# A change to a kernel

A Trainium2 kernel in raw Bass. Each change is traced through the code before it is run; then its result is given, and at the end why.

## The inputs

From the reference program:

~~~python
kernel_name = 'mk_seq_postln_d1_jaxref_r8_41af75'
~~~

The reference program's inputs, by name, type and shape:

~~~text
L0_attn_hidden_states: float32 [8, 512, 128]
L0_attn_W_in: float32 [512, 128]
L0_attn_conv_w: float32 [256, 4]
L0_attn_conv_b: float32 [256]
L0_attn_log_dt: float32 [256]
L0_attn_log_A_real: float32 [256, 8]
L0_attn_A_imag: float32 [256, 8]
L0_attn_C_re: float32 [256, 8]
L0_attn_C_im: float32 [256, 8]
L0_attn_D: float32 [256]
L0_attn_W_out: float32 [128, 256]
L0_ffn_gate_w: float32 [8, 128]
L0_ffn_gate_b: float32 [8]
L0_ffn_expert_bias: float32 [8]
L0_ffn_w1: float32 [8, 128, 512]
L0_ffn_b1: float32 [8, 512]
L0_ffn_w2: float32 [8, 512, 128]
L0_ffn_b2: float32 [8, 128]
~~~

## The kernel

This version passes the check below. Parts that the changes do not touch are left out, as marked.

~~~python
import math
from contextlib import ExitStack
import numpy as np
import concourse.bass as bass
from concourse import mybir
F32 = mybir.dt.float32
I32 = mybir.dt.int32
U32 = mybir.dt.uint32
ALU = mybir.AluOpType
ACT = mybir.ActivationFunctionType
AX = mybir.AxisListType
P = 128
BATCH, SEQ, DM = 8, 512, 128
CHAN, STATES, TAPS = 256, 8, 4
EXPERTS, DFF = 8, 512
TOKENS = BATCH * SEQ
CHUNK = P
CHUNKS = SEQ // CHUNK
TILES = TOKENS // P
PAIRS = TILES // 2
GH = 8
STRIPS, STRIP = 4, 32
PAIR = GH // STRIPS
GROUPS = CHAN // GH
LAGS = CHUNKS - 1
SCOLS = LAGS * BATCH
KLEN = CHUNK + 1
KROW = 2 * CHUNK
BLOCKS = TILES + EXPERTS - 1
# ... lines 30 to 35 left out
KINDS = EXPERTS + 1
MANY = 1000.0
EARLY_QUADS = 5
EARLY_BLOCKS = 12
assert EARLY_BLOCKS <= 4 * EARLY_QUADS - (EXPERTS - 1) and EARLY_BLOCKS % 4 == 0
QUADS = TILES // 4
ROW = DM + 4
TOKEN_COL = DM
NO_TOKEN = 1 << 17
FCH = DFF // P
EPS = 1e-5
MAGIC = float(1.5 * 2 ** 23)
TWO_PI = 6.2831850
QUARTER = float(math.pi / 2)
TURN = float(1.0 / (2.0 * math.pi))
T_SLOTS = 8
LAG_ORDER = (3, 1, 2)
X_BANKS, Z_BANKS = (0, 1, 4, 5), (2, 3, 6, 7)
# ... lines 54 to 59 stand in the diff
    if not isinstance(count, int) or count > 0:
        engine.wait_ge(semaphore, count)
def wait_apart(engine, semaphore, count):
    if not isinstance(count, int) or count > 0:
        engine.wait_ge(semaphore, count)
        engine.nop(nofuse=True)
def build(nc, hidden_t, w_in_t, conv_w, conv_b, states, d_skip, w_out, gate_w_t,
# ... lines 67 to 69 left out
    toeplitz = bass.AP(kext.tensor, 0, [[1, P], [KROW, CHAN], [1, CHUNK]])
# ... lines 71 to 73 left out
    with ctx:
        def sb(name, shape, dt=F32):
            return ctx.enter_context(nc.sbuf_tensor(name, shape, dt))
        def sem(name):
            return ctx.enter_context(nc.semaphore(name))
        banks = ctx.enter_context(nc.psum_tensor("banks", [P, 8 * 512], F32))
        bank = [banks[:, i * 512:(i + 1) * 512] for i in range(8)]
        def backwards(i, at, count):
            return bass.AP(banks[:, :].tensor, i * 512 + at, [[8 * 512, P], [CHUNK, count], [-1, CHUNK]])
        X = sb("X", [P, CHAN, TILES])
        Z = sb("Z", [P, CHAN, TILES])
        BR = sb("BR", [P, 3 * 4096])
        CR = sb("CR", [P, GROUPS * KLEN])
        TR = sb("TR", [P, T_SLOTS * GH * CHUNK])
        RE = sb("RE", [P, 4096 + 3840])
        RW, EN = RE[:, 0:4096], RE[:, 4096:]
# ... lines 90 to 98 left out
        XT = sb("XT", [P, A_BATCH, XPAD + SEQ])
# ... lines 100 to 102 left out
        BC = Wx[:, :, :].rearrange("p t c -> p (t c)").rearrange("p (k m c) -> p k m c", k=2, m=4)
# ... lines 104 to 119 left out
        ident = sb("ident", [P, P])
        LATE = 2048 + 384
        before = Win[:, 2 * GH * SCOLS:]
        ones = EN[:, 2048:2176]
        w_out_d = cbias[:, :]
        centre = sb("centre", [P, DM + EXPERTS])
        Wo = Wx[:, :, :].rearrange("p t c -> p (t c)")[:, 0:2 * (DM + EXPERTS)].rearrange("p (j c) -> p j c", j=2)
        gwT = sb("gwT", [P, EXPERTS])
        gbias = sb("gbias", [P, 3, EXPERTS])
        XG = EN[:, 2816:3328].rearrange("p (k h t) -> p k h t", k=2, h=GH)
        YT = EN[:, 3328:3840].rearrange("p (k c) -> p k c", k=2)
        GT = RW[:, 0:2048].rearrange("p (s k c) -> p s k c", s=2, k=4)
        square = RW[:, 2048:2048 + DM]
# ... lines 133 to 137 left out
        LG = EN[:, 3712:3744].rearrange("p (k e) -> p k e", k=4)
        first = EN[:, 3744:3776].rearrange("p (k e) -> p k e", k=4)
        top = EN[:, 3776:3784].rearrange("p (i k) -> p i k", i=2)
        def late(at, shape, dt=F32):
            view = CR[:, LATE + 768 + at:LATE + 768 + at + shape]
            return view if dt == F32 else view.bitcast(dt)
        pos = late(216, 4 * X1_RING, U32).rearrange("p (s k) -> p s k", s=X1_RING)
# ... lines 145 to 151 stand in the diff
        base = EN[:, 2624:2624 + KINDS]
        bexpf = late(136, BLOCKS + 1)
        bexp = late(176, BLOCKS + 1, I32)
        cnt = late(400, 6 * KINDS).rearrange("p (i e) -> p i e", e=KINDS)
# ... lines 156 to 163 stand in the diff
        B1 = BR[:, 8192:8192 + EXPERTS * FCH]
        B2 = CR[:, 0:1024].rearrange("p (e d) -> p e d", e=EXPERTS)
        rows_home = X[:, :, :].rearrange("p c t -> p (c t)")
        XS = rows_home[:, 0:ROWS_RING * ROW].rearrange("p (s c) -> p s c", s=ROWS_RING)
        F = rows_home[:, 2048:2048 + OUT_RING * DM].rearrange("p (s c) -> p s c", s=OUT_RING)
        stage_home = Z[:, :, :].rearrange("p t c -> p (t c)")
        WS = stage_home[:, 0:STAGE_RING * DFF].rearrange("p (s c) -> p s c", s=STAGE_RING)
        HT = stage_home[:, 2048:2048 + DEEP * DFF].rearrange("p (s c) -> p s c", s=DEEP)
        XsT = stage_home[:, 4096:4096 + DEEP * P].rearrange("p (s c) -> p s c", s=DEEP)
        est = stage_home[:, 4608:4608 + DEEP * 6].rearrange("p (s c) -> p s c", s=DEEP)
        emv = stage_home[:, 4640:4640 + DEEP * 2].rearrange("p (s c) -> p s c", s=DEEP)
        esd = stage_home[:, 4648:4648 + DEEP]
        ers = stage_home[:, 4652:4652 + DEEP]
        x_pairs = X[:, :, :].rearrange("p c (h j b) -> p c h j b", h=2, b=BATCH)
# ... lines 178 to 196 left out
        s_vstep = sem("vector_step")
# ... lines 198 to 239 left out
        s_sq = sem("squares_summed")
        s_sqrt = sem("root_table_loaded")
        s_sd = sem("deviation_ready")
        s_rs = sem("scale_ready")
        s_x1 = sem("x1_ready")
        s_lg = sem("logits_ready")
        s_top = sem("maxima_ready")
        s_empty = sem("empty_rows_ready")
# ... lines 248 to 253 stand in the diff
        s_first = sem("block_rows_ready")
# ... lines 255 to 260 stand in the diff
        s_ext = sem("slots_t_copied")
        s_up = sem("hidden_summed")
        s_ws = [sem(f"first_weights_staged{k}") for k in range(STAGE_RING)]
        s_b1 = sem("first_biases_loaded")
        s_ht = sem("hidden_ready")
        s_dn = sem("expert_out_summed")
        s_f1 = sem("residual_added_to_block")
# ... lines 268 to 277 left out
        def block_of(step, behind):
            n = step - behind
            return n if 0 <= n < BLOCKS else None
        def table_values(engine, which, n, last):
            return nc.values_load_multi_w_load_instructions(
                which[0:1, n:n + 4], engines=[engine.engine], min_val=0, max_val=last,
                skip_runtime_bounds_check_because="the table is counted on the chip and clamped to its range")[1]
# ... lines 285 to 295 left out
        def stage_weights(queue, n, e):
            wait_past(queue, s_up, n - (STAGE_RING - 1))
            queue.dma_start(WS[:, n % STAGE_RING, :], w1.rearrange("e d f -> (e d) f")[bass.ds(e * P, P), :])\
                 .then_inc(s_ws[n % STAGE_RING], 16)
# ... lines 300 to 304 left out
        def _(sp):
            sp.dma_start(prm[:, :, :], states).then_inc(s_params, 16)
            sp.dma_start(cw_row[:, :], conv_w.rearrange("t c -> (t c)").unsqueeze(0)).then_inc(s_cw, 16)
            for b in range(2, A_BATCH):
                load_batch(sp, b)
            sp.dma_start(cbias[:, :], conv_b.to_broadcast([P, CHAN])).then_inc(s_cb, 16)
            sp.dma_start(dskip[:, :], d_skip).then_inc(s_late, 16)
            sp.dma_start(gwT[:, :], gate_w_t).then_inc(s_late, 16)
            sp.dma_start(gbias[:, 0, :], gate_b.to_broadcast([P, EXPERTS])).then_inc(s_late, 16)
            sp.dma_start(gbias[:, 1, :], expert_bias.to_broadcast([P, EXPERTS])).then_inc(s_late, 16)
# ... lines 315 to 326 left out
            for b in range(A_BATCH, BATCH):
# ... lines 328 to 330 left out
                sp.dma_start(rows_of[:, filled:filled + turns, :],
                             empties.unsqueeze(1).to_broadcast([P, turns, FILL_ROWS * ROW])).then_inc(s_fill, 16)
# ... lines 333 to 337 left out
            def load_toeplitz(r, k):
# ... lines 339 to 341 left out
                sp.dma_start(Tring[:, k, :, :], toeplitz[:, bass.ds(group * GH, GH), :]).then_inc(s_t[k], 16)
# ... lines 343 to 350 left out
            sp.dma_start(B1, b1).then_inc(s_b1, 16)
            sp.dma_start(W2.rearrange("p e q -> p (e q)"), w2).then_inc(s_ew, 16)
            sp.dma_start(B2.rearrange("p e d -> p (e d)"), b2.to_broadcast([P, EXPERTS * DM])).then_inc(s_ew, 16)
            for n in range(QUADS - A_BATCH):
                sp.wait_ge(s_o, n * 4 + 4)
                load_batch(sp, n)
            last_row = EMPTY_ROW
            def load_slots(n, row):
                slot, turn = n % ROWS_RING, n // ROWS_RING
                if turn:
                    old = n - ROWS_RING
# ... lines 362 to 367 stand in the diff
            for n in range(EARLY_QUADS):
                sp.wait_ge(s_sc[(n + A_BATCH) % BATCH], 64)
            for n in range(4):
                load_slots(n, rows[n])
            for g in range(4, BLOCKS, 4):
                if g == EARLY_BLOCKS:
                    sp.wait_ge(s_be2, 2)
                    sp.wait_ge(s_first, 2)
                    for n in range(EARLY_QUADS, QUADS):
                        sp.wait_ge(s_sc[(n + A_BATCH) % BATCH], 64)
                rows = table_values(sp, first_row, g, last_row)
                experts = table_values(sp, bexp, g, EXPERTS - 1)
                for k in range(min(4, BLOCKS - g)):
                    load_slots(g + k, rows[k])
                    stage_weights(sp, g + k, experts[k])
            for k in range(OUT_RING):
                sp.wait_ge(s_out[k], 16 * ((BLOCKS - 1 - k) // OUT_RING + 1))
        @block.gpsimd
        def _(pool):
            nc.gpsimd.memset(XT[:, :, 0:XPAD], 0.0).then_inc(s_pad, 1)
            nc.gpsimd.iota(jrow[:, :], [[1, KLEN]], base=0, channel_multiplier=0, allow_small_or_imprecise_dtypes=True)
            nc.gpsimd.iota(tau[:, :], [[CHUNK, LAGS]], base=CHUNK - 1, channel_multiplier=-1,
# ... lines 390 to 396 left out
            nc.gpsimd.affine_select(out=mask16[:, :], in_=mask16[:, :], compare_op=ALU.is_ge, fill=0.0, base=0,
                                    pattern=[[-STRIP // 2, 2], [-STRIP, STRIPS], [-STATES, PAIR]], channel_multiplier=1).then_inc(s_pstep, 1)
            pool.wait_ge(s_pstep, 3)
            nc.gpsimd.affine_select(out=mask16[:, :], in_=mask16[:, :], compare_op=ALU.is_ge, fill=0.0, base=STATES - 1,
                                    pattern=[[STRIP // 2, 2], [STRIP, STRIPS], [STATES, PAIR]], channel_multiplier=-1).then_inc(s_pstep, 1)
            pool.wait_ge(s_pstep, 4)
            nc.gpsimd.tensor_tensor(mask8[:, :], mask16[:, 0:GH], mask16[:, GH:2 * GH], ALU.add).then_inc(s_const, 1)
# ... lines 404 to 409 left out
            nc.gpsimd.affine_select(out=ident[:, :], in_=ident[:, :], compare_op=ALU.is_equal, fill=0.0, base=0,
                                    pattern=[[-1, P]], channel_multiplier=1).then_inc(s_const, 1)
            def group_tables(r, k):
# ... lines 413 to 416 left out
                nc.gpsimd.tensor_tensor(
                    BC[:, k, 0:LAGS, :].rearrange("p m (s r n) -> p (m s) r n", s=STRIPS, r=2),
                    Btab[:, :, :, :, :, one].rearrange("p m s r n g -> p (m s) r (n g)"),
                    falls.unsqueeze(2).to_broadcast([P, LAGS * STRIPS, 2, PAIR * STATES]), ALU.mult).then_inc(s_bc, 1)
            pool.wait_ge(s_c, 2)
            nc.gpsimd.memset(ones, 1.0)
            nc.gpsimd.iota(erow, [[-1, EXPERTS]], base=EXPERTS, channel_multiplier=0, allow_small_or_imprecise_dtypes=True)
            def up_or_down(view, first_up, step_up, first_down, step_down):
                pairs = view.rearrange("p (q r) -> p r q", r=2)
                for r, at, step in ((0, first_up, step_up), (1, first_down, step_down)):
                    nc.gpsimd.iota(pairs[:, r, :], [[step, EXPERTS // 2]], base=at, channel_multiplier=0,
                                   allow_small_or_imprecise_dtypes=True)
            up_or_down(ebase, 0, REGION, 1 - REGION, -REGION)
            up_or_down(free_row, 0, REGION, 1 - REGION, -REGION)
            up_or_down(base[:, 0:EXPERTS], 0, REGION, REGION - P, REGION)
            up_or_down(back[:, 0:EXPERTS], -P, 0, P, 0)
            nc.gpsimd.memset(base[:, EXPERTS:], float(EMPTY_ROW))
            nc.gpsimd.memset(back[:, EXPERTS:], 0.0)
            nc.gpsimd.memset(row_steps[:, :, EXPERTS:], 0.0)
            for r, step in ((0, P), (1, -P)):
                nc.gpsimd.iota(row_steps[:, :, 0:EXPERTS].rearrange("p b (q r) -> p r b q", r=2)[:, r, :, :],
                               [[step, BLOCKS + 1], [0, EXPERTS // 2]], base=0, channel_multiplier=0,
# ... lines 439 to 447 stand in the diff
            for k in range(2):
                group_tables(0, k)
            with pool.Fori(1, GROUPS // 2) as r:
                for k in range(2):
                    group_tables(r, k)
            def dispatch(s):
                at = quad_of(s, 0)
                if at:
                    n, slot, batch = at
                    wait_apart(pool, s_pos, n + 1)
                    wait_apart(pool, s_x1, n + 1)
                    if n == 0:
                        pool.wait_ge(s_rconst, 1)
                        pool.wait_ge(s_fill, 16 * len(FILLS))
                    for k in range(4):
# ... lines 463 to 468 stand in the diff
            nc.gpsimd.iota(x1_tokens[:, :, TOKEN_COL].bitcast(U32), [[P, TILES]], base=0, channel_multiplier=1)\
              .then_inc(s_rconst, 1)
            for s in range(QUADS):
                dispatch(s)
            for n in range(BLOCKS):
                slot = n % OUT_RING
                wait_apart(pool, s_f7, n + 1)
                pool.indirect_dma_start(
                    out_rows, bass.IndirectOffsetOnAxis(XS[:, n % ROWS_RING, TOKEN_COL:TOKEN_COL + 1].bitcast(U32), 0),
                    F[:, slot, :], None, bounds_check=TOKENS - 1, oob_is_err=False).then_inc(s_out[slot], 16)
        @block.scalar
        def _(act):
# ... lines 481 to 490 left out
            def c_decay(groups):
                for g in groups:
                    last = nc.scalar.activation(Ctab[:, g, :], jrow[:, :], ACT.Exp, scale=sm[:, AR, g:g + 1])
                last.then_inc(s_ce, 1)
# ... lines 495 to 499 left out
            def keep_z(i, k):
                n = i * 4 + k
                act.wait_ge(s_a, n + 1)
                nc.scalar.activation(z_pairs[:, :, k % 2, :, bass.ds(i * 2 + k // 2, 1)].rearrange("p c j b -> p j (c b)"),
                                     bank[Z_BANKS[k]][:, :].rearrange("p (j c) -> p j c", j=2), ACT.Copy).then_inc(s_z, 1)
            def state_sines(i):
                for q, scale, bias in ((1, TWO_PI, 0.0), (0, -TWO_PI, quarter[:, :])):
                    rows = Btab[:, LAG_ORDER[i] - 1, :, q, :, :].rearrange("p s n g -> p s (n g)")
                    act.wait_ge(s_bt, i * 2 + 2)
                    nc.scalar.activation(rows, rows, ACT.Sin, scale=scale, bias=bias).then_inc(s_bs, 1)
# ... lines 510 to 515 left out
            def c_turns(half):
                act.wait_ge(s_phi, 1)
                for g in range(half * 16, half * 16 + 16):
                    last = nc.scalar.activation(turnsC[:, g, :], jrow[:, :], ACT.Identity, scale=sm[:, TURNS, g:g + 1],
                                                bias=sm[:, PHI, g:g + 1])
                last.then_inc(s_cl, 1)
# ... lines 522 to 551 left out
            def group_input(r, k):
                g = r * 2 + k
                wait_past(act, s_tm, g - 1)
                nc.scalar.activation(XG[:, k, :, :], X[:, bass.ds(g * GH, GH), :], ACT.Silu).then_inc(s_xg, 1)
            def group_product(r, k):
                g = r * 2 + k
                wait_past(act, s_y, g - 1)
                nc.scalar.activation(BC[:, k, LAGS, :], Ctab[:, bass.ds(g, 1), 1:KLEN].rearrange("p g j -> p (g j)"),
                                     ACT.Copy).then_inc(s_cc, 1)
                act.wait_ge(s_tm, g + 1)
                later_first = backwards(k, CHUNK - 1, 2)
                nc.scalar.activation(YT[:, k, :].rearrange("p (j u) -> p j u", j=2), later_first, ACT.Copy).then_inc(s_yt, 1)
# ... lines 564 to 581 left out
            def copy_gated(s):
                at = quad_of(s, 0)
                if at:
                    n, slot, batch = at
                    wait_past(act, s_o, n * 4 - 4)
                    for j in range(2 if n else 1):
                        act.wait_ge(s_tp, n * 4 + (j * 2 + 2))
                        nc.scalar.activation(GT[:, slot, j * 2:j * 2 + 2, :].rearrange("p k c -> p (k c)"), bank[j],
                                             ACT.Copy).then_inc(s_gt, 1)
            def squares(s):
                at = quad_of(s, 1)
                if at:
                    n, slot, batch = at
                    wait_past(act, s_rs, n - 1)
                    for k in range(4):
                        act.wait_ge(s_o, n * 4 + (k // 2 * 2 + 2))
                        wait_past(act, s_sq, n * 4 + k)
                        nc.scalar.activation(square, projected(slot, k)[:, 0:DM], ACT.Square,
                                             accum_out=ssq[:, slot, k:k + 1]).then_inc(s_sq, 1)
            def deviation(s):
                at = quad_of(s, 1)
                if at:
                    n, slot, batch = at
                    act.wait_ge(s_sq, n * 4 + 4)
                    act.wait_ge(s_sqrt, 1)
                    nc.scalar.activation(sd[:, slot, :], ssq[:, slot, :], ACT.Sqrt, scale=1.0 / DM, bias=epscol[:, :])\
                      .then_inc(s_sd, 1)
            nc.scalar.activation(sd[:, 0, 0:1], epscol[:, :], ACT.Sqrt).then_inc(s_sqrt, 1)
            for s in range(QUADS + 1):
                if s != 1:
                    copy_gated(s)
                squares(s)
                deviation(s)
                if s == 1:
                    copy_gated(s)
            def copy_slots(step):
                n = block_of(step, 0)
# ... lines 619 to 625 stand in the diff
                    part = slice(n // 2 * 2 % DEEP, n % DEEP + 1)
                    act.wait_ge(s_f4, n + 1)
                    nc.scalar.activation(esd[:, part], emv[:, part, 1], ACT.Sqrt, bias=epscol[:, :]).then_inc(s_f5, 1)
            def bias_and_relu(step, experts):
                n = block_of(step, 1)
                if n is not None:
                    slot = n % DEEP
# ... lines 633 to 645 stand in the diff
                expert_deviations(step)
                bias_and_relu(step, experts)
                if step and step % 4 == 0 and step < BLOCKS:
                    if step == EARLY_BLOCKS:
                        act.wait_ge(s_be2, 2)
                    experts = table_values(act, bexp, step, EXPERTS - 1)
        @block.vector
        def _(dve):
            steps = [0]
            def done(instruction):
                steps[0] += 1
                instruction.then_inc(s_vstep, 1)
                dve.wait_ge(s_vstep, steps[0])
            tt = nc.vector.tensor_tensor
            ts = nc.vector.tensor_scalar
            stt = nc.vector.scalar_tensor_tensor
# ... lines 662 to 665 left out
            done(stt(v(AR), v(DT), -1.0, v(EA), ALU.mult, ALU.mult))
            done(stt(v(AI), v(DT), TURN, prm[:, A_IM, :], ALU.mult, ALU.mult))
# ... lines 668 to 671 left out
            tt(smt[:, :, :], smt[:, :, :], sm[:, T1:T1 + 2, :], ALU.subtract).then_inc(s_ang, 1)
            dve.wait_ge(s_win, 16)
            dve.wait_ge(s_cwb, 2)
            for j in range(2):
                tt(Wx[:, j * 2:j * 2 + 2, :], Win[:, 0:CHAN].unsqueeze(1).to_broadcast([P, 2, CHAN]),
                   bank[6 + j][:, :].rearrange("p (t c) -> p t c", t=2), ALU.mult).then_inc(s_wx, 1)
            def bias(i, k):
# ... lines 679 to 681 left out
                tt(x_pairs[:, :, k % 2, :, b].rearrange("p c j b -> p j (c b)"),
                   bank[X_BANKS[k]][:, :].rearrange("p (j c) -> p j c", j=2),
                   cbias[:, :].unsqueeze(1).to_broadcast([P, 2, CHAN]), ALU.add).then_inc(s_xb, 1)
            def state_turns(i, step):
                lag = tau[:, LAG_ORDER[i] - 1:LAG_ORDER[i]]
                for half in range(2):
# ... lines 688 to 690 left out
                    if step:
                        dve.wait_ge(s_bw, i * 6 + ((step - 1) * 2 + half + 1))
                    if step == 0:
                        ts(cosine, row, lag, MAGIC, ALU.mult, ALU.add).then_inc(s_bw, 1)
                    elif step == 1:
                        ts(cosine, cosine, MAGIC, None, ALU.subtract).then_inc(s_bw, 1)
                    elif step == 2:
                        stt(sine, row, lag, cosine, ALU.mult, ALU.subtract).then_inc(s_bw, 1)
                    else:
                        stt(cosine, sine, -1.0, sine, ALU.mult, ALU.max).then_inc(s_bt, 1)
# ... lines 701 to 735 left out
            ts(v(T3), v(T1), 1.0, None, ALU.add).then_inc(s_rat, 1)
# ... lines 737 to 756 left out
            ts(v(PHI), v(PHI), phase[:, :], None, ALU.add).then_inc(s_phi, 1)
# ... lines 758 to 761 left out
            tt(at, v(AMP).rearrange("p (a b) -> p a b", b=4).unsqueeze(3).to_broadcast([P, GROUPS // 4, 4, GH]),
               mask16[:, 0:GH].unsqueeze(1).unsqueeze(1).to_broadcast([P, GROUPS // 4, 4, GH]), ALU.mult).then_inc(s_sel, 1)
            def c_fraction(half):
# ... lines 765 to 768 left out
                tt(part, part, whole, ALU.subtract).then_inc(s_ct, 1)
# ... lines 770 to 811 left out
            tt(Kx[:, :, CHUNK - 1], Kx[:, :, CHUNK - 1], dskip[:, :], ALU.add).then_inc(s_kx, 1)
            for k in range(1, 4):
                bias(3, k)
            def states(r, k):
# ... lines 816 to 818 left out
                shape = [P, STRIPS, PAIR, SCOLS]
# ... lines 820 to 824 left out
            def output(r, k):
# ... lines 826 to 830 left out
                tt(group, bank[4 + k][:, 0:GH * TILES], gates, ALU.mult).then_inc(s_yc, 1)
# ... lines 832 to 834 left out
            ts(centre[:, 0:DM], ident[:, :], 1.0 / DM, None, ALU.subtract).then_inc(s_ctr, 1)
            tt(gbias[:, 2, :], gbias[:, 0, :], gbias[:, 1, :], ALU.add).then_inc(s_ctr, 1)
# ... lines 837 to 845 left out
            nc.vector.tensor_copy(centre[:, DM:], bank[2][:, 0:EXPERTS]).then_inc(s_gw, 1)
            output(GROUPS // 2 - 1, 1)
            dve.wait_ge(s_wop, 1)
            nc.vector.tensor_copy(Wo.rearrange("p j c -> p (j c)"), bank[3][:, 0:2 * (DM + EXPERTS)])\
              .then_inc(s_wox, 1)
            def scale(s):
                at = quad_of(s, 1)
                if at:
                    n, slot, batch = at
                    dve.wait_ge(s_sd, n + 1)
# ... lines 856 to 861 stand in the diff
                    n, slot, batch = at
                    dve.wait_ge(s_o, n * 4 + 4)
                    dve.wait_ge(s_rs, n + 1)
                    tt(LG.rearrange("p (b k) e -> p b k e", b=2), all_projected(slot, DM, EXPERTS),
                       rs[:, slot, :].rearrange("p (b k) -> p b k", b=2).unsqueeze(3).to_broadcast([P, 2, 2, EXPERTS]),
                       ALU.mult).then_inc(s_lg, 1)
                    dve.wait_ge(s_lg, n * 2 + 1)
                    tt(LG, LG, gbias[:, 2, :].unsqueeze(1).to_broadcast([P, 4, EXPERTS]), ALU.add).then_inc(s_lg, 1)
                    dve.wait_ge(s_lg, n * 2 + 2)
                    nc.vector.tensor_reduce(top[:, 0, :], LG, AX.X, ALU.max).then_inc(s_top, 1)
                    dve.wait_ge(s_top, n * 4 + 1)
                    tt(first, LG, each_expert(top[:, 0, :]), ALU.is_equal).then_inc(s_top, 1)
                    dve.wait_ge(s_top, n * 4 + 2)
                    tt(first, first, erow.unsqueeze(1).to_broadcast([P, 4, EXPERTS]), ALU.mult).then_inc(s_top, 1)
# ... lines 876 to 882 stand in the diff
                    n, slot, batch = at
                    tt(X1[:, batch, :, 0:DM].rearrange("p (b k) c -> p b k c", b=2), all_projected(slot, 0, DM),
                       rs[:, slot, :].rearrange("p (b k) -> p b k", b=2).unsqueeze(3).to_broadcast([P, 2, 2, DM]),
                       ALU.mult).then_inc(s_x1, 1)
            def places(s):
                at = quad_of(s, 2)
# ... lines 889 to 964 stand in the diff
                dve.wait_ge(s_f5, n // 2 + 1)
                nc.vector.reciprocal(ers[:, part], esd[:, part]).then_inc(s_f6, 1)
            def second_bias(n, e):
                slot = n % OUT_RING
                dve.wait_ge(s_f1, n + 1)
                tt(F[:, slot, :], F[:, slot, :], B2[:, bass.ds(e, 1), :].rearrange("p e d -> p (e d)"), ALU.add)\
                  .then_inc(s_f2, 1)
            def normalize(n):
                slot, deep = n % OUT_RING, n % DEEP
                dve.wait_ge(s_f6, n // 2 + 1)
                ts(F[:, slot, :], F[:, slot, :], emv[:, deep, 0:1], ers[:, deep:deep + 1], ALU.subtract, ALU.mult)\
                  .then_inc(s_f7, 1)
            def moments(n):
                slot, deep = n % OUT_RING, n % DEEP
                dve.wait_ge(s_f2, n + 1)
                nc.vector.bn_stats(est[:, deep, :], F[:, slot, :]).then_inc(s_f3, 1)
                wait_apart(dve, s_f3, n + 1)
                nc.vector.bn_aggr(emv[:, deep, :], est[:, deep, :]).then_inc(s_f4, 1)
            experts = table_values(dve, bexp, 0, EXPERTS - 1)
            for new in range(BLOCKS + 2):
                if new < BLOCKS:
                    residual(new)
                if new >= 2 and new % 2 == 0:
                    scales_of(new - 2)
                if new < BLOCKS:
                    second_bias(new, experts[new % 4])
                if new >= 2:
# ... lines 992 to 998 stand in the diff
            mm = nc.tensor.matmul
            def project(i, k):
                n = i * 4 + k
                batch = i * 2 + k // 2
                slot = batch % A_BATCH
                pe.wait_ge(s_xt[slot], (batch // A_BATCH + 1) * 16)
# ... lines 1005 to 1008 left out
                for j in range(2):
                    chunk = k % 2 * 2 + j
                    for tap in range(TAPS):
                        at = chunk * CHUNK + tap
                        mm(bank[X_BANKS[k]][:, j * CHAN:(j + 1) * CHAN], XT[:, slot, at:at + CHUNK], Wx[:, tap, :],
                           start=(tap == 0), stop=(tap == TAPS - 1))
                    at = XPAD + chunk * CHUNK
                    last = mm(bank[Z_BANKS[k]][:, j * CHAN:(j + 1) * CHAN], XT[:, slot, at:at + CHUNK], Win[:, CHAN:],
                              start=True, stop=True)
                last.then_inc(s_a, 1)
            pe.wait_ge(s_one, 1)
            pe.wait_ge(s_cw, 16)
            for j in range(2):
                mm(bank[6 + j][:, :], one_row[:, :], cw_row[:, j * 512:j * 512 + 512], start=True, stop=True).then_inc(s_cwb, 1)
# ... lines 1023 to 1030 left out
            for q in range(4):
                for strip in range(4):
                    for half in range(2):
                        g = half * 16 + strip * 4 + q
                        last = mm(bank[4 + half][strip * 32:strip * 32 + 32, 0:CHUNK], Sel[:, g, :], Ctab[:, g, 0:CHUNK],
                                  start=(q == 0), stop=(q == 3))
            last.then_inc(s_kp, 1)
            for i, k in steps[13:]:
                project(i, k)
            def mix(r, k):
# ... lines 1041 to 1047 left out
                for lag in range(LAGS):
                    cols = SCOLS - lag * BATCH
                    for strip in range(STRIPS):
                        at = slice(strip * STRIP, (strip + 1) * STRIP)
                        last = mm(out_s[at, :, lag * BATCH:], BC[:, k % 2, lag, at],
                                  xg[:, strip * PAIR:(strip + 1) * PAIR, 0:cols], start=(lag == 0), stop=(lag == LAGS - 1))
                last.then_inc(s_s, 1)
                pe.wait_ge(s_t[k], (r + 1) * 16)
                wait_past(pe, s_yt, g - 1)
                for h in range(GH):
                    at, part = h // 4 * P, h % 4 * TILES
                    last = mm(yt[part:part + TILES, at:at + P], xg[:, h, :], Tring[:, k, h, :], start=True, stop=True)
                last.then_inc(s_tm, 1)
# ... lines 1061 to 1085 left out
            mm(bank[2][:, 0:EXPERTS], centre[:, 0:DM], gwT[:, :], start=True, stop=True).then_inc(s_gwp, 1)
# ... lines 1087 to 1089 left out
            for j in range(2):
                last = mm(bank[3][:, j * (DM + EXPERTS):(j + 1) * (DM + EXPERTS)], w_out_d[:, j * P:j * P + P], centre[:, :],
                          start=True, stop=True)
            last.then_inc(s_wop, 1)
            pe.wait_ge(s_yc, GROUPS)
            def transpose_gated(s):
                at = quad_of(s, 0)
                if at:
                    n, slot, batch = at
                    for k in range(4):
                        wait_past(pe, s_gt, n * 2 + (k // 2 - 1))
                        for j in range(2):
                            at = (k % 2) * 256 + j * P
                            last = nc.tensor.transpose(bank[k // 2][:, at:at + P], X[:, j * P:j * P + P, batch + k * BATCH],
                                                       ident[:, :])
                        last.then_inc(s_tp, 1)
            def output_projection(s):
                at = quad_of(s, 1)
                if at:
                    n, slot, batch = at
                    wait_past(pe, s_x1, n - 1)
                    wait_past(pe, s_sq, (n - 1) * 4)
                    pe.wait_ge(s_wox, 1)
                    pe.wait_ge(s_xt[batch % A_BATCH], 32 + 16 * (batch < A_BATCH))
                    for k in range(4):
                        pe.wait_ge(s_gt, n * 2 + (k // 2 + 1 if n else 2))
                        at = XPAD + k * CHUNK
                        mm(projected(slot, k), XT[:, batch % A_BATCH, at:at + CHUNK], centre[:, :], start=True, stop=False)
                        for j in range(2):
                            last = mm(projected(slot, k), GT[:, slot, k, j * P:j * P + P], Wo[:, j, :], start=False,
                                      stop=(j == 1))
                        last.then_inc(s_o, 1)
            def count(s):
                at = quad_of(s, 2)
# ... lines 1124 to 1156 stand in the diff
                    stage = n % STAGE_RING
                    pe.wait_ge(s_ws[stage], (n // STAGE_RING + 1) * 16)
# ... lines 1159 to 1165 stand in the diff
                n = block_of(step, 3)
                if n is not None:
                    pe.wait_ge(s_ht, n + 1)
# ... lines 1169 to 1180 stand in the diff
                    if step - 3 == EARLY_BLOCKS:
                        pe.wait_ge(s_be2, 2)
                    experts = table_values(pe, bexp, step - 3, EXPERTS - 1)
                down(step, experts)
_ORDER = ("hidden_t", "w_in_t", "conv_w", "conv_b", "states", "d_skip",
          "w_out", "gate_w_t", "gate_b", "expert_bias", "w1", "b1", "w2", "b2")
def kernel(**inputs):
# ... lines 1188 to 1192 left out
    def by_group(x):
        return x.reshape((GH, GROUPS) + x.shape[1:]).swapaxes(0, 1).reshape(x.shape)
# ... lines 1195 to 1222 left out
        args.append(nc.dram_tensor(name, x.shape, _mybir.dt.from_np(x.dtype), kind="ExternalInput").ap())
# ... lines 1224 to 1227 left out
~~~

## The check

Each version is built for the chip and then run in the instruction-level simulator with its race detector on. The run must end, and the outputs must be finite and agree with the reference within bounds. A version can fail by a data race, a semaphore race, a deadlock, NaN or inf, wrong values, a read of memory that it has not written, or a refusal by the build. The simulator fills memory that was never written with NaN and refuses most reads of bytes that still belong to an earlier tile. The race detector takes semaphore waits and drains, with what follows from them, as order. Queue order serves between TensorE's matmuls and transposes, except in the row-tile case below; on another engine it does not order a compute instruction's write after an earlier compute instruction's read, whatever the distance. It also counts as data races, when nothing orders them, two engines on one PSUM bank and 32-partition quadrant, reads included; two matmuls from different row tiles of one tiling mode into one bank and quadrant; and two Pool instructions in which different Q7 cores both read or both write the same 16 partitions, the cores being counted from each operand's start partition. A wait on an engine's compute instruction covers its earlier compute instructions. Most reads of SBUF or PSUM bytes last written under another tensor's name are refused, padding included.

## Change 1, to the kernel above

~~~diff
--- before.py
+++ after.py
@@ -54,6 +54,8 @@
 A_BATCH = 4
 XPAD = TAPS - 1
 EARLY = 14
+UP_BANKS, SLOT_BANKS, DOWN_BANKS = (0, 1, 4, 5), (2, 3), (6, 7)
+AHEAD = 2
 ROWS_RING, OUT_RING, STAGE_RING, DEEP = 12, 8, 4, 4
 X1_RING = 8
 def wait_past(engine, semaphore, count):
@@ -145,7 +147,6 @@
         posf = late(44, 4)
         ebase = EN[:, 2176:2184]
         free_row = EN[:, 2184:2192]
-        total = late(72, EXPERTS)
         brow = EN[:, 2200:2200 + BLOCKS + 1]
         row_steps = EN[:, 2240:2240 + (BLOCKS + 1) * KINDS].rearrange("p (b e) -> p b e", e=KINDS)
         back = EN[:, 2608:2608 + KINDS]
@@ -156,8 +157,11 @@
         erow = EN[:, 2192:2200]
         bstart = late(264, BLOCKS + 1)
         first_row = late(304, BLOCKS + 1, I32)
-        OH = EN[:, 0:64].rearrange("p (s k e) -> p s k e", s=2, e=EXPERTS)
-        place = EN[:, 64:96].rearrange("p (k e) -> p k e", e=EXPERTS)
+        OH = EN[:, 0:80].rearrange("p (s e k) -> p s e k", s=2, e=EXPERTS)
+        upto = EN[:, 80:160].rearrange("p (s c) -> p s c", s=2)
+        carry = EN[:, 192:232]
+        full_from = EN[:, 232:248].rearrange("p (i e) -> p i e", i=2)
+        place = EN[:, 160:192].rearrange("p (k e) -> p k e", e=EXPERTS)
         passed, begun, block_rows = [EN[:, at:at + (BLOCKS + 1) * KINDS].rearrange("p (b e) -> p b e", e=KINDS)
                                      for at in (768, 1152, 1536)]
         W2 = BR[:, 4096:8192].rearrange("p (e q) -> p e q", e=EXPERTS)
@@ -248,6 +252,7 @@
         s_fill = sem("slots_emptied")
         s_pl = sem("places_step")
         s_oh = sem("one_hot_ready")
+        s_upto = sem("one_hot_summed")
         s_cp = sem("counts_ready")
         s_pos = sem("positions_ready")
         s_be2 = sem("block_experts_ready")
@@ -255,6 +260,7 @@
         s_sc = [sem(f"rows_dispatched{k}") for k in range(X1_RING)]
         s_rconst = sem("dispatch_constants_ready")
         s_cconst = sem("counting_constants_ready")
+        s_oc = sem("one_hot_constants_ready")
         s_ew = sem("expert_weights_loaded")
         s_xs = [sem(f"slots_loaded{k}") for k in range(ROWS_RING)]
         s_ep = sem("slots_transposed")
@@ -362,6 +368,9 @@
                     sp.wait_ge(s_out[old % OUT_RING], (old // OUT_RING + 1) * 16)
                 sp.dma_start(XS[:, slot, :], slots_dram[bass.ds(row, P), :]).then_inc(s_xs[slot], 16)
             sp.wait_ge(s_be2, 1)
+            experts = table_values(sp, bexp, 0, EXPERTS - 1)
+            for n in range(STAGE_RING):
+                stage_weights(sp, n, experts[n])
             sp.wait_ge(s_first, 1)
             rows = table_values(sp, first_row, 0, last_row)
             sp.wait_ge(s_tp, QUADS * 4)
@@ -439,9 +448,9 @@
                                allow_small_or_imprecise_dtypes=True)
             nc.gpsimd.iota(brow, [[1, BLOCKS + 1]], base=0, channel_multiplier=0, allow_small_or_imprecise_dtypes=True)
             pool.wait_ge(s_a, PAIRS)
-            nc.gpsimd.memset(before, 1.0).then_inc(s_cconst, 1)
+            nc.gpsimd.memset(before, 0.0).then_inc(s_cconst, 1)
             pool.wait_ge(s_cconst, 1)
-            nc.gpsimd.affine_select(out=before, in_=before, compare_op=ALU.is_gt, fill=0.0, base=0, pattern=[[1, P]],
+            nc.gpsimd.affine_select(out=before, in_=before, compare_op=ALU.is_gt, fill=-1.0, base=0, pattern=[[1, P]],
                                     channel_multiplier=-1).then_inc(s_cconst, 1)
             pool.wait_ge(s_bs, LAGS * 2)
             pool.wait_ge(s_be, LAGS)
@@ -463,6 +472,10 @@
                         pool.indirect_dma_start(slots_dram, bass.IndirectOffsetOnAxis(pos[:, batch, k:k + 1], 0),
                                                 X1[:, batch, k, :], None).then_inc(s_sc[batch], 16)
             pool.wait_ge(s_yc, GROUPS)
+            nc.gpsimd.memset(OH[:, :, :, 4], 0.0)
+            nc.gpsimd.memset(carry, 1.0).then_inc(s_oc, 1)
+            pool.wait_ge(s_oc, 1)
+            nc.gpsimd.memset(carry.rearrange("p (e k) -> p e k", e=EXPERTS)[:, :, 0], 0.0).then_inc(s_oc, 1)
             nc.gpsimd.memset(cnt[:, 5, EXPERTS:], 0.0)
             nc.gpsimd.memset(cnt[:, 1, EXPERTS:], MANY)
             nc.gpsimd.memset(x1_tokens[:, :, TOKEN_COL + 1:], 0.0)
@@ -619,7 +632,7 @@
                 if n is not None:
                     act.wait_ge(s_ep, n + 1)
                     wait_past(act, s_up, n - (DEEP - 1))
-                    nc.scalar.activation(XsT[:, n % DEEP, :], bank[4 + n % 2][:, 0:P], ACT.Copy).then_inc(s_ext, 1)
+                    nc.scalar.activation(XsT[:, n % DEEP, :], bank[SLOT_BANKS[n % 2]][:, 0:P], ACT.Copy).then_inc(s_ext, 1)
             def expert_deviations(step):
                 n = block_of(step, 5)
                 if n is not None and (n % 2 or n == BLOCKS - 1):
@@ -633,13 +646,11 @@
                     act.wait_ge(s_up, n + 1)
                     wait_past(act, s_dn, n - (DEEP - 1))
                     for c in range(FCH):
-                        last = nc.scalar.activation(HT[:, slot, c * P:c * P + P], bank[n % 4][:, c * P:c * P + P], ACT.Relu,
-                                                    bias=B1[:, bass.ds(experts[n % 4] * FCH + c, 1)])
+                        last = nc.scalar.activation(HT[:, slot, c * P:c * P + P], bank[UP_BANKS[n % 4]][:, c * P:c * P + P],
+                                                    ACT.Relu, bias=B1[:, bass.ds(experts[n % 4] * FCH + c, 1)])
                     last.then_inc(s_ht, 1)
             act.wait_ge(s_be2, 1)
             experts = table_values(act, bexp, 0, EXPERTS - 1)
-            for n in range(STAGE_RING):
-                stage_weights(act, n, experts[n])
             act.wait_ge(s_b1, 16)
             for step in range(BLOCKS + 5):
                 copy_slots(step)
@@ -856,6 +867,8 @@
                     nc.vector.reciprocal(rs[:, slot, :], sd[:, slot, :]).then_inc(s_rs, 1)
             def each_expert(a):
                 return a.unsqueeze(2).to_broadcast([P, 4, EXPERTS])
+            def hot(slot):
+                return OH[:, slot, :, 0:4].rearrange("p e k -> p k e")
             def choose(s):
                 at = quad_of(s, 1)
                 if at:
@@ -876,7 +889,10 @@
                     dve.wait_ge(s_top, n * 4 + 3)
                     nc.vector.tensor_reduce(top[:, 1, :], first, AX.X, ALU.max).then_inc(s_top, 1)
                     dve.wait_ge(s_top, n * 4 + 4)
-                    tt(OH[:, slot, :, :], first, each_expert(top[:, 1, :]), ALU.is_equal).then_inc(s_oh, 1)
+                    tt(hot(slot), first, each_expert(top[:, 1, :]), ALU.is_equal).then_inc(s_oh, 1)
+                    dve.wait_ge(s_oh, n + 1)
+                    nc.vector.tensor_tensor_scan(upto[:, slot, :], carry, OH[:, slot, :, :].rearrange("p e k -> p (e k)"), 0.0,
+                                                 ALU.mult, ALU.add).then_inc(s_upto, 1)
             def normalize_quad(s):
                 at = quad_of(s, 1)
                 if at:
@@ -889,76 +905,79 @@
                 if at:
                     n, slot, batch = at
                     dve.wait_ge(s_cp, n + 1)
-                    wait_past(dve, s_pl, n * 5)
-                    counted = bank[6 + slot][:, 0:32].rearrange("p (k e) -> p k e", k=4)
-                    tt(place, counted, free_row.unsqueeze(1).to_broadcast([P, 4, EXPERTS]), ALU.add).then_inc(s_pl, 1)
-                    nc.vector.tensor_reduce(total, bank[6 + slot][:, 32:64].rearrange("p (k e) -> p e k", k=4), AX.X, ALU.add)\
-                      .then_inc(s_pl, 1)
-                    dve.wait_ge(s_pl, n * 5 + 2)
-                    tt(place, place, OH[:, slot, :, :], ALU.mult).then_inc(s_pl, 1)
-                    tt(free_row, free_row, total, ALU.add).then_inc(s_pl, 1)
-                    dve.wait_ge(s_pl, n * 5 + 4)
+                    wait_past(dve, s_pl, n * 4)
+                    counted = bank[6 + slot][:, 0:40].rearrange("p (e k) -> p k e", e=EXPERTS)
+                    tt(place, counted[:, 0:4, :], free_row.unsqueeze(1).to_broadcast([P, 4, EXPERTS]), ALU.add).then_inc(s_pl, 1)
+                    dve.wait_ge(s_pl, n * 4 + 1)
+                    tt(place, place, hot(slot), ALU.mult).then_inc(s_pl, 1)
+                    tt(free_row, free_row, counted[:, 4, :], ALU.add).then_inc(s_pl, 1)
+                    dve.wait_ge(s_pl, n * 4 + 3)
                     nc.vector.tensor_reduce(posf, place, AX.X, ALU.add).then_inc(s_pl, 1)
-                    dve.wait_ge(s_pl, n * 5 + 5)
+                    dve.wait_ge(s_pl, n * 4 + 4)
                     stt(pos[:, batch, :], posf, -1.0, posf, ALU.mult, ALU.max).then_inc(s_pos, 1)
-            def block_table(quads, at, end):
-                c = lambda i: cnt[:, i, :]
-                blocks, taken = c(1)[:, 0:EXPERTS], c(5)[:, 0:EXPERTS]
+            c = lambda i: cnt[:, i, :]
+            blocks, taken = c(1)[:, 0:EXPERTS], c(5)[:, 0:EXPERTS]
+            def kinds_of(at, end):
                 count = end - at
                 shape = [P, count, KINDS]
-                each_kind = lambda a: a.unsqueeze(1).to_broadcast(shape)
-                each_block = brow[:, 0:count].unsqueeze(2).to_broadcast(shape)
-                over, under, rows = passed[:, 0:count, :], begun[:, 0:count, :], block_rows[:, 0:count, :]
-                spare_rows = P - 1.0 if at else 0.0
-                dve.wait_ge(s_pl, quads * 5)
-                done(tt(c(0)[:, 0:EXPERTS], free_row, ebase, ALU.subtract))
-                done(ts(blocks, c(0)[:, 0:EXPERTS], 1.0 / P, spare_rows / P - 0.5 + 0.5 / P, ALU.mult, ALU.add))
+                return (count, lambda a: a.unsqueeze(1).to_broadcast(shape), brow[:, 0:count].unsqueeze(2).to_broadcast(shape),
+                        passed[:, 0:count, :], begun[:, 0:count, :], block_rows[:, 0:count, :])
+            def blocks_by_expert(quads, at):
+                if at:
+                    done(ts(taken, c(3)[:, 0:EXPERTS], -1.0, float(EARLY_BLOCKS), ALU.mult, ALU.add))
+                    done(stt(taken, taken, 0.0, blocks, ALU.max, ALU.min))
+                dve.wait_ge(s_pl, quads * 4)
+                done(stt(blocks, free_row, 1.0 / P, full_from[:, 1 if at else 0, :], ALU.mult, ALU.subtract))
                 done(ts(blocks, blocks, MAGIC, MAGIC, ALU.add, ALU.subtract))
                 if at:
                     done(tt(blocks, blocks, taken, ALU.subtract))
-                dve.wait_ge(s_rconst, 1)
                 done(nc.vector.tensor_tensor_scan(c(2), ones[:, 0:1].to_broadcast([P, KINDS]), c(1), 0.0, ALU.mult, ALU.add))
+            def experts_of_blocks(at, end):
+                count, each_kind, each_block, over, under, rows = kinds_of(at, end)
                 tt(c(3), c(2), c(1), ALU.subtract)
                 done(tt(over, each_kind(c(2)), each_block, ALU.is_le))
+                tt(under, each_kind(c(3)), each_block, ALU.is_le)
                 done(nc.vector.tensor_reduce(bexpf[:, 0:count], over, AX.X, ALU.add))
-                tt(under, each_kind(c(3)), each_block, ALU.is_le)
-                done(ts(bexpf[:, 0:count], bexpf[:, 0:count], EXPERTS - 1.0, None, ALU.min))
-                nc.vector.tensor_copy(bexp[:, at:end], bexpf[:, 0:count]).then_inc(s_be2, 1)
-                if at:
-                    tt(c(4), c(3), c(5), ALU.subtract)
-                    done(tt(under, under, over, ALU.subtract))
-                    done(tt(c(4), c(4), back, ALU.mult))
-                else:
-                    tt(c(4), c(3), back, ALU.mult)
-                    done(tt(under, under, over, ALU.subtract))
+                ts(bexp[:, at:end], bexpf[:, 0:count], EXPERTS - 1.0, None, ALU.min).then_inc(s_be2, 1)
+                if at:
+                    done(tt(c(4), c(3), c(5), ALU.subtract))
+            def rows_of_kinds(at, end):
+                count, each_kind, each_block, over, under, rows = kinds_of(at, end)
+                tt(c(4), c(4) if at else c(3), back, ALU.mult)
+                done(tt(under, under, over, ALU.subtract))
                 done(tt(c(4), c(4), base, ALU.add))
+            def rows_of_blocks(at, end):
+                count, each_kind, each_block, over, under, rows = kinds_of(at, end)
                 done(tt(rows, row_steps[:, 0:count, :], each_kind(c(4)), ALU.add))
                 done(tt(rows, rows, under, ALU.mult))
                 done(nc.vector.tensor_reduce(bstart[:, 0:count], rows, AX.X, ALU.add))
                 nc.vector.tensor_copy(first_row[:, at:end], bstart[:, 0:count]).then_inc(s_first, 1)
-                if not at:
-                    done(ts(taken, c(3)[:, 0:EXPERTS], -1.0, float(EARLY_BLOCKS), ALU.mult, ALU.add))
-                    done(stt(taken, taken, 0.0, blocks, ALU.max, ALU.min))
                 dve.wait_ge(s_first, 2 if at else 1)
             dve.wait_ge(s_yc, GROUPS)
             dve.wait_ge(s_cconst, 2)
+            dve.wait_ge(s_oc, 2)
+            dve.wait_ge(s_rconst, 1)
+            ts(full_from[:, 0, :], ebase, 1.0 / P, 0.5 - 0.5 / P, ALU.mult, ALU.add)
+            done(ts(full_from[:, 1, :], ebase, 1.0 / P, 0.5 - 0.5 / P - (P - 1.0) / P, ALU.mult, ALU.add))
             dve.wait_ge(s_tp, 4)
             nc.vector.tensor_copy(GT[:, 0, 2:4, :].rearrange("p k c -> p (k c)"), bank[1]).then_inc(s_gt, 1)
             for s in range(QUADS + 2):
                 places(s)
                 if s - 1 == EARLY_QUADS:
-                    block_table(EARLY_QUADS, 0, EARLY_BLOCKS)
+                    blocks_by_expert(EARLY_QUADS, 0)
+                    experts_of_blocks(0, EARLY_BLOCKS)
+                    rows_of_kinds(0, EARLY_BLOCKS)
+                    rows_of_blocks(0, EARLY_BLOCKS)
                 scale(s)
                 choose(s)
                 normalize_quad(s)
-            block_table(QUADS, EARLY_BLOCKS, BLOCKS + 1)
             dve.wait_ge(s_ew, 32)
             dve.wait_ge(s_be2, 1)
             def residual(n):
                 slot = n % OUT_RING
                 dve.wait_ge(s_dn, n + 1)
                 wait_past(dve, s_out[slot], n // OUT_RING * 16)
-                tt(F[:, slot, :], bank[6 + n % 2][:, 0:P], XS[:, n % ROWS_RING, 0:DM], ALU.add).then_inc(s_f1, 1)
+                tt(F[:, slot, :], bank[DOWN_BANKS[n % 2]][:, 0:P], XS[:, n % ROWS_RING, 0:DM], ALU.add).then_inc(s_f1, 1)
             def scales_of(n):
                 last = min(n + 1, BLOCKS - 1)
                 part = slice(n % DEEP, last % DEEP + 1)
@@ -992,7 +1011,17 @@
                     normalize(new - 2)
                 if new < BLOCKS:
                     moments(new)
+                    if new == 0:
+                        blocks_by_expert(QUADS, EARLY_BLOCKS)
+                    elif new == 1:
+                        experts_of_blocks(EARLY_BLOCKS, BLOCKS + 1)
+                    elif new == 2:
+                        rows_of_kinds(EARLY_BLOCKS, BLOCKS + 1)
+                    elif new == 3:
+                        rows_of_blocks(EARLY_BLOCKS, BLOCKS + 1)
                     if new % 4 == 3 and new + 1 < BLOCKS:
+                        if new + 1 == EARLY_BLOCKS:
+                            dve.wait_ge(s_be2, 2)
                         experts = table_values(dve, bexp, new + 1, EXPERTS - 1)
         @block.tensor
         def _(pe):
@@ -1124,33 +1153,29 @@
                 if at:
                     n, slot, batch = at
                     pe.wait_ge(s_oh, n + 1)
-                    wait_past(pe, s_pl, (n - 1) * 5)
-                    flat = lambda a: a.rearrange("p k e -> p (k e)")
-                    hot = OH[:, slot, :, :]
-                    counted = bank[6 + slot]
-                    mm(counted[:, 0:32], before[:, :], flat(hot), start=True, stop=False)
-                    for m in range(1, 4):
-                        mm(counted[:, m * EXPERTS:32], ones[:, :], flat(hot[:, 0:4 - m, :]), start=False, stop=(m == 3))
-                    mm(counted[:, 32:64], ones[:, :], flat(hot), start=True, stop=True).then_inc(s_cp, 1)
+                    pe.wait_ge(s_oc, 2)
+                    wait_past(pe, s_pl, (n - 1) * 4)
+                    counted = bank[6 + slot][:, 0:40]
+                    mm(counted, before[:, :], OH[:, slot, :, :].rearrange("p e k -> p (e k)"), start=True, stop=False)
+                    pe.wait_ge(s_upto, n + 1)
+                    mm(counted, ones[:, :], upto[:, slot, :], start=False, stop=True).then_inc(s_cp, 1)
             pe.wait_ge(s_cconst, 2)
-            for s in range(QUADS + 2):
+            for s in range(QUADS + 1):
                 if s != 1:
                     transpose_gated(s)
+                if s == 2:
+                    count(s)
                 output_projection(s)
                 if s == 1:
                     transpose_gated(s)
-                count(s)
-            pe.wait_ge(s_ew, 32)
-            pe.wait_ge(s_sq, QUADS * 4)
-            pe.wait_ge(s_x1, QUADS)
-            pe.wait_ge(s_pl, QUADS * 5)
-            pe.wait_ge(s_be2, 1)
+                if s != 2:
+                    count(s)
             def transpose_slots(step):
                 n = block_of(step, 0)
                 if n is not None:
                     pe.wait_ge(s_xs[n % ROWS_RING], (n // ROWS_RING + 1) * 16)
                     wait_past(pe, s_ext, n - 1)
-                    nc.tensor.transpose(bank[4 + n % 2][:, 0:P], XS[:, n % ROWS_RING, 0:DM], ident[:, :]).then_inc(s_ep, 1)
+                    nc.tensor.transpose(bank[SLOT_BANKS[n % 2]][:, 0:P], XS[:, n % ROWS_RING, 0:DM], ident[:, :]).then_inc(s_ep, 1)
             def up(step):
                 n = block_of(step, 1)
                 if n is not None:
@@ -1159,7 +1184,7 @@
                     pe.wait_ge(s_ext, n + 1)
                     wait_past(pe, s_ht, n - 3)
                     for c in range(FCH):
-                        last = mm(bank[n % 4][:, c * P:c * P + P], WS[:, stage, c * P:c * P + P], XsT[:, n % DEEP, :],
+                        last = mm(bank[UP_BANKS[n % 4]][:, c * P:c * P + P], WS[:, stage, c * P:c * P + P], XsT[:, n % DEEP, :],
                                   start=True, stop=True)
                     last.then_inc(s_up, 1)
             def down(step, experts):
@@ -1169,12 +1194,24 @@
                     wait_past(pe, s_f1, n - 1)
                     e = bass.ds(experts[n % 4], 1)
                     for c in range(FCH):
-                        last = mm(bank[6 + n % 2][:, 0:P], HT[:, n % DEEP, c * P:c * P + P],
+                        last = mm(bank[DOWN_BANKS[n % 2]][:, 0:P], HT[:, n % DEEP, c * P:c * P + P],
                                   W2[:, e, c * DM:(c + 1) * DM].rearrange("p e d -> p (e d)"),
                                   start=(c == 0), stop=(c == FCH - 1))
                     last.then_inc(s_dn, 1)
+            pe.wait_ge(s_sq, (QUADS - 1) * 4)
+            pe.wait_ge(s_x1, QUADS - 1)
+            for step in range(AHEAD):
+                transpose_slots(step)
+                up(step)
+            count(QUADS + 1)
+            pe.wait_ge(s_ew, 32)
+            pe.wait_ge(s_be2, 1)
+            pe.wait_ge(s_sq, QUADS * 4)
+            pe.wait_ge(s_x1, QUADS)
             experts = ()
-            for step in range(BLOCKS + 3):
+            for step in range(AHEAD, BLOCKS + 3):
+                if step == 3:
+                    pe.wait_ge(s_pl, QUADS * 4)
                 transpose_slots(step)
                 up(step)
                 if step % 4 == 3 and step - 3 < BLOCKS:
~~~

### Trace

1. The hunks, in order.
   - New `UP_BANKS` (0,1,4,5), `SLOT_BANKS` (2,3), `DOWN_BANKS` (6,7), `AHEAD = 2`.
   - `total` goes. `OH` becomes EN 0:80 as (s,e,k=5); `upto` is 80:160, `place` 160:192, `carry` 192:232, `full_from` 232:248.
   - New semaphores `s_upto`, `s_oc`.
   - First `stage_weights` calls move from act to SP.
   - `before` holds 0/-1 instead of 1/0.
   - Pool clears OH column 4 and fills `carry`.
   - Act uses the new banks.
   - DVE `choose` adds a scan; `places` takes four `s_pl` steps instead of five; `block_table` splits in four, its late half moving into the block loop.
   - PE `count` becomes two matmuls; steps 0 and 1 of the blocks run before the last count.

2. EN layout. OH is 2*8*5 = 80 and upto is 2*40 = 80. The new views end at 248 and do not overlap; `passed` starts at 768. Does Pool overwrite live data in EN 0:248? Its memsets follow `pool.wait_ge(s_yc, GROUPS)`, the last group product on DVE. Earlier EN tenants are partly in left-out lines; no printed reader of that range remains after `s_yc`.

3. Count arithmetic. `before[p,j]` keeps 0 where j-p > 0, else -1, so the first matmul gives minus the hits at partitions p >= j. The scan computes carry*state + OH with carry 0 at k=0, so upto is the inclusive sum over k within one expert. Summed over partitions this is tiles before k plus all of tile k; subtracting p >= j leaves earlier tiles plus p < j. Column 4 of OH is 0, so `counted[:, 4, :]` is the quad total. These are the old two results, as small exact integers.

4. Accumulation flags. Both matmuls cover the same 40 columns of bank 6+slot, start=True then start=False, and no other group is open there. By the Trainium skill's PSUM page the first clears the bits and overwrites, the second adds. A wait between them changes nothing.

5. Who writes each new operand first? `memset(OH[..., 4])` and `memset(carry, 1.0)` precede `s_oc` 1; Pool waits for it, then zeroes k=0 and reaches 2. DVE and PE both wait `s_oc` 2. The hot columns come from DVE: `s_oh` n+1 is waited by the scan and PE, and `s_upto` n+1 by the second matmul. Every byte of OH and upto is covered.

6. Reuse of slots. For n=2, DVE rewrites OH slot 0 in choose(3). places(2) had waited `s_cp` 1, covering PE's reads of OH and upto for n=0, and its own hot read is covered by `s_pl` 3. PE's n=2 count waits `s_pl` (2-1)*4 = 4, exactly the four increments of n=0, so bank 6 has been read. For n=7 the wait is 24 and the final total is 32.

7. Inside places. The first tt reads free_row; `s_pl` n*4+1 is waited before free_row is rewritten. +3 covers the place product and the free_row update; +4 covers posf. The previous stt's read of posf is earlier on DVE and covered by the later waits.

8. Block arithmetic. `full_from` is ebase/P + 0.5 - 0.5/P, less 127/128 for index 1. free_row/P minus it equals the old expression; the fractions are binary and the +1/256 offset leaves no rounding tie. Late `taken` reads c(3) and c(1), neither rewritten since the early table, before blocks is replaced. Both full_from rows are settled by `done`, after `s_rconst` 1.

9. Split table hazards. c(3) is covered by the `done` on over before under reads it; the `done` reduce covers under. The late c(4) subtraction is done before its multiply. The multiply is covered by the `done` on under before base is added. The int32 output of the min takes whole numbers. The 28 late kinds-rows fit the 40-row views.

10. Could the later table arrive too late? SP at g=12 waits `s_be2` 2 and `s_first` 2, which DVE gives at new=1 and new=3. Reaching new=3 needs `s_dn` 4, so blocks up to 6 or so; SP has issued rows up to 11 and weights as `s_up` permits. scales_of(0) needs act step 6, fed by PE step 6 and early blocks. PE, act and DVE each wait `s_be2` 2 at block 12. Late writes touch bexp and first_row 12:40 only, disjoint from early reads 0:12.

11. SP staging. WS is Z 0:2048. SP waits `s_be2` 1, which DVE gives after `s_yc`, so the gates in Z have been consumed. Each of the four stages has its own `s_ws`, and the `s_up` wait is absent for n < 4, as before.

12. PE ahead of the last count. Is there a cycle? Step 0 waits `s_xs[0]`: SP needs `s_first` 1, `s_tp` 32 and dispatch of quads 0..4. Those need counts 0..4, done in the PE loop (s=2..6), which itself runs to count(8), n=6. up(1) waits `s_ws[0]` and `s_ext` 1; act reaches copy_slots(0) after squares(8), needing `s_o` 32 and `s_rs` 6, all already supplied. DVE stops at `s_cp` 8 in places(9) meanwhile, and none of the above needs it. Count(9) then runs. At s=2 count(0) needs choose(1), whose inputs came at s=1. No cycle appears.

13. Banks during the overlap. Steps 0 and 1 write banks 2, 3 and 0. Bank 0 was read by copy_gated, and output_projection waited `s_gt` 16. The two-bank `all_projected` view and the 28/7 waits fit quad 6 in banks 2,3 and quad 7 in 4,5, though `projected` is left out. `s_sq` 28 and `s_x1` 7 cover act and DVE readers of quad 6. Banks 1, 4, 5 follow `s_sq` 32 and `s_x1` 8. down(0) writes bank 6 at step 3, after `s_pl` 32; bank 7 is used at step 4. Ring waits keep the same distances: up by 4, slots by 2, down by 2.

14. Forecast. The riskiest access is PE's transpose into banks 2 and 3 while quad 7 is still being read; `pe.wait_ge(s_sq, (QUADS - 1) * 4)` with `pe.wait_ge(s_x1, QUADS - 1)` closes it under the inferred mapping. The other exposure is the unseen history of EN 0:248. No printed line yields a fault, so a pass is expected.

Verdict before the run: it passes the check (chance of passing: 83 in 100).

### Result

The version passed the check. It also gave the right result on a Trainium2 chip.

## Why change 1 passed

A near version failed with a data race:

~~~text
RaceCondition: Single-core race (core 0)
READ(RE) without proper synchronization with prior op WRITE(RE) which is DVE instruction #264, but this READ is only synchronized with DVE instructions through #263.
Prior Instruction I-3721 : DVE TensorTensor wait:S[vector_step]>=62 out=[dt.float32@RE_set+5248:[[7936, 128], [1, 108]]] in=[dt.float32@CR_set+3627:[[4128, 128], [0, 12], [1, 9]], dt.float32@RE_set+6296:[[7936, 128], [1, 12], [0, 9]]] op=AluOpType.is_le 
[cut]
~~~

From that version to this one:

~~~diff
--- before.py
+++ after.py
@@ -937,6 +937,6 @@
                 tt(c(3), c(2), c(1), ALU.subtract)
                 done(tt(over, each_kind(c(2)), each_block, ALU.is_le))
+                tt(under, each_kind(c(3)), each_block, ALU.is_le)
                 done(nc.vector.tensor_reduce(bexpf[:, 0:count], over, AX.X, ALU.add))
-                tt(under, each_kind(c(3)), each_block, ALU.is_le)
                 ts(bexp[:, at:end], bexpf[:, 0:count], EXPERTS - 1.0, None, ALU.min).then_inc(s_be2, 1)
                 if at:
~~~

The easiest place to break is the chain on `under` inside DVE. `experts_of_blocks` writes it with `tt(under, each_kind(c(3)), each_block, ALU.is_le)`, without a wait of its own, and `rows_of_kinds` reads it in `done(tt(under, under, over, ALU.subtract))`. What keeps it right is the next line, `done(nc.vector.tensor_reduce(bexpf[:, 0:count], over, AX.X, ALU.add))`: its wait on `s_vstep` comes after the write, and a wait on a compute instruction covers the engine's earlier compute instructions.

The near version wrote `under` after that reduce. Its message names the `is_le` write, DVE #264, over 108 elements, which is 12 blocks by 9 kinds, so the early table. The read is synchronized only through #263, likely the reduce. The reader is likely the subtract, since with `at` 0 only the unwaited `ts(bexp...)` and the `c(4)` multiply stand between. In the late table `done(tt(c(4), c(3), c(5), ALU.subtract))` would have covered it. In the kernel before the change, `done(ts(bexpf..., ALU.min))` followed the write.

The rule comes from the check and the message: DVE queue order alone does not order a read after a write. The Trainium skill's VectorE page also says a same-engine read-after-write needs a semaphore, though it measured one intervening DVE op removing the stale read. The near version's behaviour on a chip was not run.

The trace in hindsight. The forecast was right. Step 9 decided it: "the `done` reduce covers under" is the very order that the near version lacked, although step 14 ranked the PSUM banks as the riskier place. Recounting gives 28 late rows, `s_pl` 32 at the end, `s_gt` 16 for quad 7, and waits of 28 and 7 for quad 6. Steps 2 and 13 rested on left-out lines, the earlier tenants of EN 0:248 and the mapping of `projected`. The pass settles both doubts for the simulator, and the right chip result agrees with them.

To carry over. When a block of same-engine Vector work is split or merged, check for each unwaited write that some later waited instruction stands before its first reader, on the early and the late branch separately, since a wait placed before the write covers nothing.
